# A change to a kernel

A Trainium2 kernel in raw Bass for eight cores. Each change is traced through the code before it is run; then its result is given, and at the end why.

## The inputs

From the reference program:

~~~python
kernel_name = 'mk_seq_preln_d1_jaxref_1024_e91f5b'
~~~

The reference program's inputs, by name, type and shape, before any split over the cores:

~~~text
L0_attn_x: float32 [8, 2048, 1024]
L0_attn_time_decay: float32 [1024]
L0_attn_time_first: float32 [1024]
L0_attn_time_mix_k: float32 [1, 1, 1024]
L0_attn_time_mix_v: float32 [1, 1, 1024]
L0_attn_time_mix_r: float32 [1, 1, 1024]
L0_attn_W_key: float32 [1024, 1024]
L0_attn_W_value: float32 [1024, 1024]
L0_attn_W_receptance: float32 [1024, 1024]
L0_attn_W_output: float32 [1024, 1024]
L0_ffn_router_w: float32 [1024, 16]
L0_ffn_router_bias: float32 [16]
L0_ffn_expert_gate_w: float32 [15, 1024, 512]
L0_ffn_expert_up_w: float32 [15, 1024, 512]
L0_ffn_expert_down_w: float32 [15, 512, 1024]
L0_ffn_conv_w: float32 [512, 1024, 3]
L0_ffn_shared_up_w: float32 [1024, 512]
L0_ffn_shared_down_w: float32 [512, 1024]
~~~

## The kernel

This version passes the check below. Parts that the changes do not touch are left out, as marked.

~~~python
import numpy as np
import concourse.bass as bass
import concourse.mybir as mybir
from concourse.bass_utils import run_bass_kernel_spmd
from contextlib import ExitStack
F32 = mybir.dt.float32
BF16 = mybir.dt.bfloat16
I32 = mybir.dt.int32
U32 = mybir.dt.uint32
AF = mybir.ActivationFunctionType
OP = mybir.AluOpType
AX = mybir.AxisListType
B, T, C = 8, 2048, 1024
CC = 8
NT = T // 128
NCH = 4
NU = NCH * CC
NE = 15
I = 512
ICC = 4
EPS = 1e-5
CAP = 320
NS = NE * CAP
PASSES = -(-T // CAP)
TOKTILES = [(o, min(128, CAP - o)) for o in range(0, CAP, 128)]
NTT = len(TOKTILES)
NCOL = NE * NTT
NTAB = 128 * NCOL
# ... lines 29 to 35 stand in the diff
    def __call__(self, inst, key=None):
        inst.then_inc(self.sem, 1)
        self.v += 1
        if key is not None:
# ... lines 40 to 46 stand in the diff
           ("g", s(1, 0)), ("wo", 15), ("ln2", 14), ("T2", 13), ("u", s(1, 0)),
           ("g", s(1, 1)), ("ln2", 15), ("T2", 14), ("u", s(1, 1)), ("sd", 0),
           ("g", s(1, 2)), ("T2", 15), ("sd", 1), ("u", s(1, 2)), ("lg", 3),
# ... lines 50 to 57 left out
        for ic in range(ICC):
# ... lines 59 to 65 left out
def build_one(ms, rec):
    nc = bass.Bass("TRN2", target_bir_lowering=False)
    def MS(key):
        return 1 if rec else ms[key]
# ... lines 70 to 72 left out
    wqkv_d = dram("wqkv", [CC, 128, 3 * C])
    wo_d = dram("wo", [128, CC * C])
# ... lines 75 to 80 left out
    cw_d = dram("cw", [ICC, 128, 24 * 128])
    su_d = dram("su", [128, ICC * C])
    sd_d = dram("sd", [128, ICC * C])
    rw_d = dram("rw", [128, CC * 16])
    wb_d = dram("wb_d", [len(CASTED), 128, 3 * 4096], BF16, "Internal")
    ln2_d = dram("ln2_d", [T + CAP, C], BF16, "Internal")
    l2T_d = dram("l2T_d", [NCH, 128, CC * 528], BF16, "Internal")
# ... lines 88 to 90 left out
    out_d = dram("out", [T + CAP, C], F32, "ExternalOutput")
    BASE = 16512
    pos = [BASE]
    def place(name, shape, dt, off=None):
        n = int(np.prod(shape[1:])) * (2 if dt == BF16 else 4)
        if off is None:
            off = pos[0]
            pos[0] += -(-n // 32) * 32
        return nc.alloc_sbuf_tensor_at(name, shape, dt, offset=off), off
    wqkv, o_a = place("wqkv", [128, CC, 3, CC, 128], BF16)
    mix0, o_m0 = place("mix0", [128, 3, CC, 512], BF16)
    mix1, o_m1 = place("mix1", [128, 3, CC, 512], BF16)
    mix = [mix0, mix1]
    wo, o_b = place("wo_sb", [128, CC, C], BF16)
    lnT, o_lt = place("lnT", [128, CC, 528], BF16)
    ln2T, o_l2 = place("ln2T", [128, CC, 528], BF16)
    yT0, o_y0 = place("yT0", [128, CC, 512], BF16)
    yT1, o_y1 = place("yT1", [128, CC, 512], BF16)
    yT = [yT0, yT1]
    xr0, o_x = place("xr0", [128, C], F32)
    xr1, _ = place("xr1", [128, C], F32)
    xr = [xr0, xr1]
    ln1tok, _ = place("ln1tok", [128, C], BF16)
    x1r0, o_x1 = place("x1r0", [128, C], F32)
    x1r1, _ = place("x1r1", [128, C], F32)
    x1r = [x1r0, x1r1]
    ln2tok = [place(f"ln2tok{i}", [128, C], BF16)[0] for i in range(2)]
    PQ0, o_t = place("PQ0", [128, 2, 516], F32)
    PQ1, _ = place("PQ1", [128, 2, 516], F32)
    PQ = [PQ0, PQ1]
    EV = [place(f"EV{i}", [128, 2, 512], F32)[0] for i in range(2)]
    DN, _ = place("DN", [128, 2, 512], F32)
    par, _ = place("par_sb", [128, 40], F32)
    cst, _ = place("cst_sb", [128, 80], F32)
    tri, _ = place("tri_sb", [128, 384], BF16)
    rwS, _ = place("rw_sb", [128, CC, 16], BF16)
    ewt, _ = place("ewt", [128, CC], F32)
    eut, _ = place("eut", [128, CC], F32)
    epst, _ = place("epst", [128, 1], F32)
    car, _ = place("car", [128, CC, 2], F32)
# ... lines 131 to 133 left out
    lg, _ = place("lg", [128, 4, 16], F32)
    m8, _ = place("m8", [128, 4, 8], F32)
    i8, _ = place("i8", [128, 4, 8], U32)
    oh, _ = place("oh", [128, 4, 2, 16], F32)
    ohr, _ = place("ohr", [128, 4, 2, 16], F32)
    ohb, _ = place("ohb", [128, 4, 16], BF16)
    dl, _ = place("dl", [128, 4, 20], F32)
    cnt, _ = place("cnt", [128, 16], F32)
    ssum, _ = place("ssum", [128, 4], F32)
    okt, _ = place("okt", [128, NT, 2], F32)
    kpt, _ = place("kpt", [128, NT, 2], F32)
    slt, _ = place("slt", [128, NT, 2], F32)
    ef, _ = place("ef", [128, NT, 2], F32)
    rk, _ = place("rk", [128, NT, 2], F32)
    tks, _ = place("tks", [128, NT, 2, 2], F32)
    rowi, _ = place("rowi", [128, NT, 2], I32)
    w15, _ = place("w15", [128, NT], F32)
# ... lines 151 to 161 stand in the diff
    hS = [place(f"hS{j}", [128, ICC, 512], BF16, o_y0 + 4096 * j)[0] for j in range(2)]
    hE = [place(f"hE{j}", [128, ICC, CAP], BF16, o_y1 + 2560 * j)[0] for j in range(2)]
    tabS, _ = place("tabS", [128, NCOL, 2], F32, o_y1 + 5120)
# ... lines 165 to 170 stand in the diff
    fbl, _ = place("fbl", [128, C], BF16, o_m1 + 14336)
    fbx = [place(f"fbx{j}", [128, C], F32, o_a + 4096 * j)[0] for j in range(3)]
    fidx, _ = place("fidx", [128, 2, NT], I32, o_a + 12288)
    fidx1, _ = place("fidx1", [128, NT], I32, o_a + 12416)
    fwm, _ = place("fwm", [128, NT, 2], F32, o_a + 12480)
    fz, _ = place("fz", [128, C], F32, o_a + 16384)
# ... lines 177 to 181 left out
    TRI = tri[:, 0:128]
    ONES = tri[:, 128:256]
    EYE = tri[:, 256:384]
# ... lines 185 to 196 left out
    gn = {}
    for what, a in plan:
        if what == "g":
            gn[a] = len(gn)
    with ExitStack() as st:
        sem = lambda n: st.enter_context(nc.semaphore(n))
        ps = st.enter_context(nc.psum_tensor("ps", [128, 8, 512], F32))
        pt = [ps[:, 6 + j, :].bitcast(BF16).rearrange("p (k t) -> p k t", k=CC) for j in range(2)]
        s_pe, s_dv, s_sc, s_pl = sem("s_pe"), sem("s_dv"), sem("s_sc"), sem("s_pl")
        s_par, s_cst, s_tri, s_rw, s_tk = sem("s_par"), sem("s_cst"), sem("s_tri"), sem("s_rw"), sem("s_tk")
        s_w = [sem(f"s_w{d}") for d in range(CC)]
        s_wo = sem("s_wo")
        s_x = [sem(f"s_x{i}") for i in range(2)]
        s_x0 = [sem(f"s_x0{i}") for i in range(2)]
        s_x1l = [sem(f"s_x1l{i}") for i in range(2)]
        s_x1s = [sem(f"s_x1s{i}") for i in range(2)]
        s_l2s = [sem(f"s_l2s{i}") for i in range(2)]
        s_l2T = sem("s_l2T")
        s_cw = [sem(f"s_cw{i}") for i in range(ICC)]
        s_su, s_sd = sem("s_su"), sem("s_sd")
        s_wb = [sem(f"s_wb{i}") for i in range(len(CASTED))]
        s_ew = [[sem(f"s_ew{j}_{p}") for p in range(3)] for j in range(NW)]
        s_eb = [[sem(f"s_eb{j}_{p}") for p in range(3)] for j in range(NW)]
        s_ls = [sem(f"s_ls{i}") for i in range(2)]
# ... lines 221 to 227 stand in the diff
            return e * NTT + j
        def w_here(eng, e, p):
            nth = len([f for f in range(e % NW, e + 1, NW) if (f in CASTED) == (e in CASTED)])
            eng.wait_ge((s_eb if e in CASTED else s_ew)[e % NW][p], 16 * nth)
# ... lines 232 to 234 left out
        for what, a in plan:
            if what == "sd":
                acc_order.append(("sd", a))
# ... lines 238 to 248 stand in the diff
        blk = main.enter_context(nc.Block())
        @blk.tensor
        def _(t):
            def unit(n):
                s, d, p = n // CC, n % CC, n % 2
                for b, key in enumerate(("k", "v", "r")):
                    if s == 0 and b == 0:
                        t.wait_ge(s_w[d], 16)
# ... lines 257 to 265 left out
                    for kc in range(CC):
                        mm = t.matmul(ps[:, bank, :], wqkv[:, d, b, kc, :], mix[s % 2][:, b, kc, :],
                                      start=(kc == 0), stop=(kc == CC - 1))
                    PE(mm, f"{key}{n}")
            def turn1(g):
                t.wait_ge(s_sc, MS(f"s:ln1n{g}"))
                if g >= 1:
                    t.wait_ge(s_dv, MS(f"v:l1t{g - 1}"))
                else:
                    t.wait_ge(s_tri, 16)
                for kc in range(CC):
                    mm = t.transpose(pt[0][:, kc, :], ln1tok[:, 128 * kc:128 * (kc + 1)], EYE)
                PE(mm, f"T1_{g}")
            def turn2(g):
                c, i = g // 4, g % 4
# ... lines 281 to 321 stand in the diff
                n = gn[a]
                pg = 2 * (n % 2)
                if n == 0:
                    t.wait_ge(s_sc, MS("s:e31"))
                elif n == 1:
                    t.wait_ge(s_dv, MS("v:y30"))
                else:
                    t.wait_ge(s_sc, MS(f"s:si{n - 2}"))
                if kind == "S":
                    if q == 0:
                        t.wait_ge(s_cw[ic], 16)
                    if ic == 0 and q < S_LAST:
                        t.wait_ge(s_ls[q % 2], 16 * (q // 2 + 1))
                    for kk in range(3):
                        for kc in range(CC):
                            mm = t.matmul(ps[:, pg, :], cwS[ic][:, kk * CC + kc, :], lns(q)[:, kc, 14 + kk:526 + kk],
                                          start=(kk == 0 and kc == 0), stop=(kk == 2 and kc == CC - 1))
                else:
# ... lines 340 to 345 left out
                    for kc in range(CC):
                        mm = t.matmul(ps[:, pg, 0:CAP], w_gu(q, ic, 0)[:, kc, :], xgT[q % 2][:, kc, :],
                                      start=(kc == 0), stop=(kc == CC - 1))
                PE(mm, f"g{n}")
            def up(a):
# ... lines 351 to 360 left out
                for kc in range(CC):
                    if kind == "S":
                        mm = t.matmul(ps[:, pu, :], suS[:, ic, kc, :], lns(q)[:, kc, 16:528],
                                      start=(kc == 0), stop=(kc == CC - 1))
                    else:
                        mm = t.matmul(ps[:, pu, 0:CAP], w_gu(q, ic, 1)[:, kc, :], xgT[q % 2][:, kc, :],
                                      start=(kc == 0), stop=(kc == CC - 1))
                PE(mm, f"u{n}")
            def shared_down(g):
# ... lines 370 to 376 stand in the diff
                for h in range(2):
                    for kc in range(ICC):
                        mm = t.matmul(ps[:, 4 + h, :], hS[c % 2][:, kc, 128 * i:128 * (i + 1)],
                                      sdS[:, kc, 512 * h:512 * (h + 1)], start=(kc == 0), stop=(kc == ICC - 1))
                PE(mm, f"sd{g}")
            def turn_rows(e):
                t.wait_ge(s_xg[e % 2], 16 * NTT * (e // 2 + 1))
# ... lines 384 to 392 stand in the diff
                        t.wait_ge(s_dv, MS(f"v:xt{q - 2}"))
                    for kc in range(CC):
                        mm = t.transpose(pt[q % 2][:, kc, 0:w], xg[e % 2][0:w, j, 128 * kc:128 * (kc + 1)], EYE[0:w, 0:w])
                    PE(mm, f"T{q}")
            def down(e):
                w_here(t, e, 2)
                t.wait_ge(s_dv, MS(f"v:h{gn[(('E', e), ICC - 1)]}"))
                for j, (o, w) in enumerate(TOKTILES):
                    q = ytile(e, j)
                    for h in range(2):
# ... lines 403 to 408 left out
                        for kc in range(ICC):
                            mm = t.matmul(ps[0:w, 4 + h, :], hE[e % 2][:, kc, o:o + w],
# ... lines 411 to 415 left out
            for s in range(NCH):
                for d in range(CC):
# ... lines 418 to 432 stand in the diff
                if what == "g":
                    gate(a)
                elif what == "u":
                    up(a)
# ... lines 437 to 443 stand in the diff
                    ranks(a)
                elif what == "sd":
# ... lines 446 to 451 left out
        def _(v):
# ... lines 453 to 469 left out
            def diff(s):
                if s >= 2:
                    v.wait_ge(s_pe, MS(f"t:r{8 * (s - 1) - 1}"))
                v.wait_ge(s_dv, MS(f"v:l1t{4 * s + 3}"))
# ... lines 474 to 478 left out
            def mixadd(s, b):
                settle()
                DV(v.tensor_tensor(mix[s % 2][:, b], mix[s % 2][:, b], prev, OP.add), f"x{'kvr'[b]}{s}")
# ... lines 482 to 488 stand in the diff
                d, p = n % CC, n % 2
                decay = ewt[:, d:d + 1].broadcast_to([128, 512])
# ... lines 491 to 496 stand in the diff
                v.wait_ge(s_dv, MS(f"v:ev{n}"))
                DV(v.tensor_tensor_scan(PQ[p][:, 0, 1:513], decay, EV[p][:, 0, :], car[:, d, 0:1], OP.mult, OP.add), f"P{n}")
# ... lines 499 to 504 left out
                    v.wait_ge(s_dv, MS(f"v:y{n - 1}"))
                DV(v.scalar_tensor_tensor(DN[:], EV[p][:], eut[:, d:d + 1], PQ[p][:, :, 0:512], OP.mult, OP.add), f"dn{n}")
# ... lines 507 to 523 stand in the diff
                    DV(v.max(m8[:, i, :], lg[:, i, :]))
                settle()
                for i in range(4):
                    DV(v.max_index(i8[:, i, :], m8[:, i, :], lg[:, i, :]))
                if c >= 1:
                    v.wait_ge(s_sc, MS(f"s:rex{c - 1}"))
# ... lines 530 to 538 left out
                DV(v.tensor_tensor(ohb[:], oh[:, :, 0, :], oh[:, :, 1, :], OP.add), f"oh{c}")
            def place_rows(c):
# ... lines 541 to 550 stand in the diff
                DV(v.tensor_reduce(ssum[:], dl[:, :, 0:16], AX.X, OP.add))
                v.wait_ge(s_dv, DV.v - 1)
# ... lines 553 to 579 left out
            def hmul(a):
                (kind, q), ic = a
                n = gn[a]
                v.wait_ge(s_sc, MS(f"s:si{n}"))
                v.wait_ge(s_pe, MS(f"t:u{n}"))
# ... lines 585 to 602 stand in the diff
                    q = ytile(e, j)
                    if q % 2 == 1:
                        v.wait_ge(s_pe, MS(f"t:T{q}"))
                        DV(v.tensor_copy(xgT[e % 2][:, :, o:o + w], pt[1][:, :, 0:w]), f"xt{q}")
            def yout(e):
                for j, (o, w) in enumerate(TOKTILES):
                    q = ytile(e, j)
# ... lines 610 to 616 stand in the diff
            DV(v.memset(lnT[:, :, 15:16], 0.0))
            DV(v.memset(ln2T[:, :, 0:16], 0.0), "halo")
# ... lines 619 to 629 left out
                mixmul(0, b)
                mixadd(0, b)
# ... lines 632 to 644 stand in the diff
                        if d == 3:
# ... lines 646 to 651 left out
                        if d == 6:
                            mixadd(s + 1, 1)
# ... lines 654 to 665 stand in the diff
                    place_rows(a)
                    if a == S_LAST:
# ... lines 668 to 686 left out
        def _(s_):
# ... lines 688 to 699 left out
            def first1(g):
# ... lines 701 to 706 left out
                s_.wait_ge(s_sc, SC.v)
                SC(s_.activation(scr[:, 5:6], scr[:, 1:2], AF.Copy, scale=scr[:, 4:5]))
            def stat1(g):
                s_.wait_ge(s_x[g % 2], 16 * ((g - 4) // 2 + 2))
                s_.wait_ge(s_pe, MS(f"t:T1_{g - 1}"))
                ln_stats(xr[g % 2][:], st1[g % 2], ln1tok[:])
            def norm1(g):
                s_.wait_ge(s_sc, SC.v)
                if g >= 1:
                    s_.wait_ge(s_pe, MS(f"t:T1_{g - 1}"))
# ... lines 717 to 723 stand in the diff
                    s_.wait_ge(s_pe, MS(f"t:T2_{g - 2}"))
                    s_.wait_ge(s_l2s[g % 2], 16 * (g // 2))
                ln_stats(x1r[g % 2][:], st2[g % 2], ln2tok[g % 2][:])
            def norm2(g):
                s_.wait_ge(s_sc, SC.v)
                SC(s_.activation(ln2tok[g % 2][:], x1r[g % 2][:], AF.Identity, scale=st2[g % 2][:, 4:5],
                                 bias=st2[g % 2][:, 5:6]), f"ln2n{g}")
            def land2(g):
                c, i = g // 4, g % 4
                if i == 0 and c >= 1:
                    s_.wait_ge(s_l2T, 16 * c)
                    s_.wait_ge(s_pe, MS(f"t:lg{c - 1}"))
                    s_.wait_ge(s_sc, SC.v)
                    SC(s_.activation(ln2T[:, :, 14:16], ln2T[:, :, 526:528], AF.Copy))
                if g == 0:
# ... lines 739 to 744 stand in the diff
                s_.wait_ge(s_pe, MS(f"t:k{n}"))
                SC(s_.activation(EV[n % 2][:, 1, :], ps[:, 0, :], AF.Exp), f"e{n}")
# ... lines 747 to 749 left out
            def rec_(n):
                s_.wait_ge(s_dv, MS(f"v:D{n}"))
                SC(s_.activation(ps[:, 2 + n % 2, :], ps[:, 2 + n % 2, :], AF.Ln))
                s_.wait_ge(s_sc, SC.v)
                SC(s_.activation(ps[:, 2 + n % 2, :], ps[:, 2 + n % 2, :], AF.Exp, scale=-1.0), f"rec{n}")
            def rex(c):
                s_.wait_ge(s_dv, MS(f"v:dl{c}"))
                SC(s_.activation(dl[:, :, 0:17], dl[:, :, 0:17], AF.Exp), f"rex{c}")
# ... lines 758 to 766 left out
            def land_rows(e):
                for j, (o, w) in enumerate(TOKTILES):
                    q = ytile(e, j)
                    if q % 2 == 0:
                        s_.wait_ge(s_pe, MS(f"t:T{q}"))
                        SC(s_.activation(xgT[e % 2][:, :, o:o + w], pt[0][:, :, 0:w], AF.Copy), f"xt{q}")
            def yout(e):
                for j, (o, w) in enumerate(TOKTILES):
                    q = ytile(e, j)
# ... lines 776 to 782 stand in the diff
                norm1(g)
            s_.wait_ge(s_par, 16)
            SC(s_.activation(ewt[:], par[:, 8:16], AF.Exp))
            s_.wait_ge(s_sc, SC.v)
# ... lines 787 to 790 left out
            for s in range(NCH):
                for d in range(CC):
# ... lines 793 to 826 stand in the diff
                    if a == 0:
                        for i in range(2):
                            s_.wait_ge(s_x1s[i], 16 * 8)
                            s_.wait_ge(s_l2s[i], 16 * 8)
# ... lines 831 to 835 left out
        def _(g_):
            pieces = [(k, p) for k in range(len(CASTED)) for p in range(3)]
# ... lines 838 to 841 left out
            def carry(n):
# ... lines 843 to 845 left out
                if CC <= n + 2 < NU:
                    g_.wait_ge(s_pl, MS(f"p:co{n + 2 - CC}"))
                    PL(g_.tensor_copy(PQ[p][:, :, 0:1], car[:, (n + 2) % CC, :].unsqueeze(2)), f"ci{n + 2}")
            def table(c):
                g_.wait_ge(s_dv, MS(f"v:rows{c}"))
                if c == 0:
                    g_.wait_ge(s_t0, 16)
# ... lines 853 to 856 left out
            def expert_w(e):
# ... lines 858 to 866 stand in the diff
                    else:
                        g_.wait_ge(s_pe, MS(f"t:d{ytile(e - NW, NTT - 1)}_1"))
                    g_.dma_start(wt[e % NW][:, 4096 * p:4096 * (p + 1)], ew_d[e][:, 4096 * p:4096 * (p + 1)]
                                 ).then_inc(s_ew[e % NW][p], 16)
# ... lines 871 to 877 stand in the diff
                    g_.wait_ge(s_pe, MS(f"t:T{ytile(e - 2, NTT - 1)}"))
                for j, (o, w) in enumerate(TOKTILES):
                    q = ytile(e, j)
                    g_.indirect_dma_start(xg[e % 2][0:w, j, :], None, ln2_d[:],
                                          bass.IndirectOffsetOnAxis(ap=idxS[0:w, q:q + 1], axis=0)
                                          ).then_inc(s_xg[e % 2], 16)
            def shared_add(g):
                n = acc_no("sd", g)
                if g == 0:
# ... lines 887 to 893 stand in the diff
                    q = ytile(e, j)
                    n = acc_no("dn", q)
# ... lines 896 to 929 stand in the diff
                    table(a)
                elif what == "sd":
                    shared_add(a)
                    if a == 5:
                        rows_in(0)
                        rows_in(1)
# ... lines 936 to 945 stand in the diff
        @blk.sync
        def _(sy):
            def ld_x(g):
                if g in (2, 3):
                    sy.dma_start(x1r[g - 2][:], x_d[128 * g:128 * (g + 1), :]).then_inc(s_x0[g - 2], 16)
                    return
                if g >= 4:
                    sy.wait_ge(s_sc, MS(f"s:ln1n{g - 2 if g >= 6 else g - 4}"))
                sy.dma_start(xr[g % 2][:], x_d[128 * g:128 * (g + 1), :]).then_inc(s_x[g % 2], 16)
            def ld_x1(g):
                if g < 2:
                    sy.wait_ge(s_sc, MS(f"s:ln1n{g + 2}"))
                else:
                    sy.wait_ge(s_x1s[g % 2], 16 * (g // 2))
# ... lines 960 to 973 stand in the diff
                    sy.wait_ge(s_dv, MS("v:xr3"))
                elif q == 1:
                    sy.wait_ge(s_sc, MS("s:ln1n15"))
                    sy.wait_ge(s_pe, MS("t:T1_15"))
                else:
                    sy.wait_ge(s_pe, MS(f"t:u{gn[(('S', q - 2), ICC - 1)]}"))
                sy.dma_start(lnS[q % 2][:].rearrange("p k t -> p (k t)"), l2T_d[q]).then_inc(s_ls[q % 2], 16)
            def ld_l2r(g):
# ... lines 982 to 988 stand in the diff
                    return
# ... lines 990 to 997 stand in the diff
                        sy.wait_ge(s_pe, MS(f"t:d{ytile(e - NW, NTT - 1)}_1"))
                    sy.dma_start(wt[e % NW][:, 4096 * p:4096 * (p + 1)],
                                 wb_d[CASTED.index(e)][:, 4096 * p:4096 * (p + 1)]).then_inc(s_eb[e % NW][p], 16)
            for g in range(4):
                ld_x(g)
            sy.dma_start(par[:], par_d[:]).then_inc(s_par, 16)
            sy.dma_start(cst[:], cst_d[:]).then_inc(s_cst, 16)
            sy.dma_start(tks[:].rearrange("p a b c -> p (a b c)"), tk_d[:]).then_inc(s_tk, 16)
# ... lines 1006 to 1009 left out
            sy.wait_ge(s_dv, MS("v:zero"))
            for o, w in TOKTILES:
# ... lines 1012 to 1048 stand in the diff
            ld_l2r(0)
            ld_l2r(1)
            ld_l2r(2)
# ... lines 1052 to 1058 stand in the diff
                ld_l2r(g)
            for e in range(2, NE):
                expert_w(e)
        main.close()
        def landed(eng, s_dma, n):
            eng.wait_ge(s_dma, 16 * n)
            if s_dma is s_fg:
                eng.dma_reset(range(s_dma.num, s_dma.num + 1))
            eng.sem_clear(s_dma)
# ... lines 1068 to 1181 left out
    wqkv = np.stack([rows(f32("L0_attn_W_" + n).T).reshape(128, CC, CC, 128) for n in ("key", "value", "receptance")])
# ... lines 1183 to 1209 left out
~~~

## The check

Each version is built for the chip and then run in the instruction-level simulator with its race detector on. The run must end, and the outputs must be finite and agree with the reference within bounds. A version can fail by a data race, a semaphore race, a deadlock, NaN or inf, wrong values, a read of memory that it has not written, or a refusal by the build. The simulator fills memory that was never written with NaN and refuses most reads of bytes that still belong to an earlier tile. The race detector takes semaphore waits and drains, with what follows from them, as order. Queue order serves between TensorE's matmuls and transposes, except in the row-tile case below; on another engine it does not order a compute instruction's write after an earlier compute instruction's read, whatever the distance. It also counts as data races, when nothing orders them, two engines on one PSUM bank and 32-partition quadrant, reads included; two matmuls from different row tiles of one tiling mode into one bank and quadrant; and two Pool instructions in which different Q7 cores both read or both write the same 16 partitions, the cores being counted from each operand's start partition. A wait on an engine's compute instruction covers its earlier compute instructions. Most reads of SBUF or PSUM bytes last written under another tensor's name are refused, padding included.

## Change 1, to the kernel above

~~~diff
--- before.py
+++ after.py
@@ -29,7 +29,9 @@
 S_LAST = NCH - 1
 NW = 4
 CASTED = (2, 3, 5, 6, 8, 9, 11, 12, 14)
-CAST_UNITS = [n for n in range(3, NU) if n % 3 != 1]
+CAST_UNITS = range(6, 24)
+NY = 6
+WO_AT = {1: [(0, 0)], 2: [(0, 1)], 3: [(1, 0)], 4: [(1, 1)], 5: [(2, 0), (2, 1)], 6: [(3, 0)], 7: [(3, 1)]}
 class Done:
     def __init__(self, sem, ms, px):
         self.sem, self.ms, self.px, self.v = sem, ms, px, 0
@@ -40,7 +42,7 @@
             self.ms[self.px + ":" + key] = self.v
 def stages():
     s = lambda q, ic: (("S", q), ic)
-    out = [("g", s(0, 0)), ("T2", 11), ("u", s(0, 0)), ("lg", 2),
+    out = [("ln2", 11), ("g", s(0, 0)), ("T2", 11), ("u", s(0, 0)), ("lg", 2),
            ("g", s(0, 1)), ("wo", 12), ("u", s(0, 1)), ("rk", 2),
            ("g", s(0, 2)), ("wo", 13), ("ln2", 12), ("u", s(0, 2)),
            ("g", s(0, 3)), ("wo", 14), ("ln2", 13), ("T2", 12), ("u", s(0, 3)),
@@ -151,11 +153,11 @@
     flg, _ = place("flg", [128, 1], F32)
     flg_i, _ = place("flg_i", [128, 1], I32)
     assert pos[0] <= 212863, pos[0]
-    w_off = [o_m0, o_m1, o_a, o_a + 24576]
+    w_off = [o_a + 24576, o_m1, o_m0, o_a]
     wt = [place(f"wt{j}", [128, 3 * 4096], BF16, w_off[j])[0] for j in range(NW)]
-    cwS = [place(f"cwS{ic}", [128, 24, 128], BF16, o_a + 6144 * ic)[0] for ic in range(ICC)]
-    suS, _ = place("suS", [128, ICC, CC, 128], BF16, o_a + 6144 * 4)
-    sdS, _ = place("sdS", [128, ICC, C], BF16, o_a + 6144 * 6)
+    cwS = [place(f"cwS{ic}", [128, 24, 128], BF16, o_m0 + 6144 * ic)[0] for ic in range(ICC)]
+    suS, _ = place("suS", [128, ICC, CC, 128], BF16, o_a)
+    sdS, _ = place("sdS", [128, ICC, C], BF16, o_a + 8192)
     xg = [place(f"xg{j}", [128, NTT, C], BF16, o_b + 6144 * j)[0] for j in range(2)]
     l2r = [place(f"l2r{j}", [128, C], BF16, o_b + 12288 + 2048 * j)[0] for j in range(2)]
     lnS = [place("lnS0", [128, CC, 528], BF16, o_lt)[0], place("lnS1", [128, CC, 528], BF16, o_x)[0]]
@@ -165,6 +167,7 @@
     idxS, _ = place("idxS", [128, NCOL], I32, o_y1 + 5632)
     xgT = [place(f"xgT{j}", [128, CC, CAP], BF16, o_x1 + 5120 * j)[0] for j in range(2)]
     ysb = [place(f"ysb{j}", [128, C], F32, o_t + 4096 * j)[0] for j in range(4)]
+    ysb += [place(f"ysb{4 + j}", [128, C], F32, o_x + 4096 * j)[0] for j in range(2)]
     sg = [place(f"sg{j}", [128, 512], F32, o_t + 16384 + 2048 * j)[0] for j in range(2)]
     fbs, _ = place("fbs", [128, CAP], F32, o_m1)
     fby = [place(f"fby{j}", [128, C], F32, o_m1 + 2048 + 4096 * j)[0] for j in range(3)]
@@ -221,7 +224,7 @@
         s_l2r = [sem(f"s_l2r{i}") for i in range(2)]
         s_t0, s_tb, s_tab, s_z = sem("s_t0"), sem("s_tb"), sem("s_tab"), sem("s_z")
         s_xg = [sem(f"s_xg{i}") for i in range(2)]
-        s_acc = [sem(f"s_acc{i}") for i in range(4)]
+        s_acc = [sem(f"s_acc{i}") for i in range(NY)]
         s_fg, s_fs = sem("s_fg"), sem("s_fs")
         PE, DV, SC, PL = Done(s_pe, ms, "t"), Done(s_dv, ms, "v"), Done(s_sc, ms, "s"), Done(s_pl, ms, "p")
         def ytile(e, j):
@@ -238,11 +241,13 @@
             if what == "dn":
                 acc_order += [("dn", ytile(a, j)) for j in range(NTT)]
         def ring_free(eng, n):
-            if n >= 4:
-                eng.wait_ge(s_acc[n % 4], 16 * (n // 4))
+            if n >= NY:
+                eng.wait_ge(s_acc[n % NY], 16 * (n // NY))
+            elif n >= 4:
+                eng.wait_ge(s_pe, MS(f"t:u{gn[(('S', 1), ICC - 1)]}"))
         def acc_all(eng, n):
-            for r in range(4):
-                k = (n - r + 3) // 4
+            for r in range(NY):
+                k = (n - r + NY - 1) // NY
                 if k > 0:
                     eng.wait_ge(s_acc[r], 16 * k)
         main = ExitStack()
@@ -281,41 +286,39 @@
                 t.wait_ge(s_sc, MS(f"s:ln2n{g}"))
                 if g >= 1:
                     t.wait_ge(s_sc, MS(f"s:l2t{g - 1}"))
-                if i == 0 and c >= 1:
-                    t.wait_ge(s_dv, MS(f"v:rkf{c - 1}"))
                 for kc in range(CC):
                     mm = t.transpose(pt[1][:, kc, :], ln2tok[g % 2][:, 128 * kc:128 * (kc + 1)], EYE)
                 PE(mm, f"T2_{g}")
-            def wo_tile(g):
+            def wo_half(g, h):
                 c, i = g // 4, g % 4
-                if g == 0:
+                if g == 0 and h == 0:
                     t.wait_ge(s_wo, 16)
-                if i == 0:
+                if i == 0 and h == 0:
                     t.wait_ge(s_dv, MS(f"v:y{8 * c + 7}"))
                 if g >= 1:
-                    t.wait_ge(s_dv, MS(f"v:x1_{g - 1}"))
-                for h in range(2):
-                    for kc in range(CC):
-                        mm = t.matmul(ps[:, 4 + h, :], yT[c % 2][:, kc, 128 * i:128 * (i + 1)],
-                                      wo[:, kc, 512 * h:512 * (h + 1)], start=(kc == 0), stop=(kc == CC - 1))
-                PE(mm, f"wo{g}")
+                    t.wait_ge(s_dv, MS(f"v:x1_{g - 1}_{h}"))
+                for kc in range(CC):
+                    mm = t.matmul(ps[:, 4 + h, :], yT[c % 2][:, kc, 128 * i:128 * (i + 1)],
+                                  wo[:, kc, 512 * h:512 * (h + 1)], start=(kc == 0), stop=(kc == CC - 1))
+                PE(mm, f"wo{g}_{h}")
             def logits(c):
                 if c == 0:
                     t.wait_ge(s_rw, 16)
                 t.wait_ge(s_sc, MS(f"s:l2t{4 * c + 3}"))
+                t.wait_ge(s_dv, MS(f"v:rkf{c - 1}" if c >= 1 else "v:l1t15"))
                 for i in range(4):
                     for kc in range(CC):
-                        mm = t.matmul(ps[:, 7, 16 * i:16 * (i + 1)], ln2T[:, kc, 16 + 128 * i:144 + 128 * i],
+                        mm = t.matmul(ps[:, 6, 16 * i:16 * (i + 1)], ln2T[:, kc, 16 + 128 * i:144 + 128 * i],
                                       rwS[:, kc, :], start=(kc == 0), stop=(kc == CC - 1))
                 PE(mm, f"lg{c}")
             def ranks(c):
                 t.wait_ge(s_dv, MS(f"v:oh{c}"))
                 for i in range(4):
                     for j in range(i):
-                        t.matmul(ps[:, 7, 16 * i:16 * (i + 1)], ONES, ohb[:, j, :], start=(j == 0), stop=False)
-                    t.matmul(ps[:, 7, 16 * i:16 * (i + 1)], TRI, ohb[:, i, :], start=(i == 0), stop=True)
+                        t.matmul(ps[:, 6, 16 * i:16 * (i + 1)], ONES, ohb[:, j, :], start=(j == 0), stop=False)
+                    t.matmul(ps[:, 6, 16 * i:16 * (i + 1)], TRI, ohb[:, i, :], start=(i == 0), stop=True)
                 for j in range(4):
-                    mm = t.matmul(ps[:, 7, 64:80], ONES, ohb[:, j, :], start=(j == 0), stop=(j == 3))
+                    mm = t.matmul(ps[:, 6, 64:80], ONES, ohb[:, j, :], start=(j == 0), stop=(j == 3))
                 PE(mm, f"rk{c}")
             def gate(a):
                 (kind, q), ic = a
@@ -370,7 +373,7 @@
                 c, i = g // 4, g % 4
                 if g == 0:
                     t.wait_ge(s_sd, 16)
-                    t.wait_ge(s_dv, MS("v:x1_15"))
+                    t.wait_ge(s_dv, MS("v:x1_15_1"))
                 else:
                     t.wait_ge(s_dv, MS(f"v:so{g - 1}"))
                 t.wait_ge(s_dv, MS(f"v:h{gn[(('S', c), ICC - 1)]}"))
@@ -384,9 +387,9 @@
                 for j, (o, w) in enumerate(TOKTILES):
                     q = ytile(e, j)
                     if q == 0:
-                        t.wait_ge(s_dv, MS("v:l1t15"))
+                        t.wait_ge(s_dv, MS(f"v:rkf{S_LAST}"))
                     elif q == 1:
-                        t.wait_ge(s_dv, MS(f"v:rkf{S_LAST}"))
+                        t.wait_ge(s_sc, MS("s:l2t15"))
                     elif q % 2 == 0:
                         t.wait_ge(s_sc, MS(f"s:xt{q - 2}"))
                     else:
@@ -418,15 +421,16 @@
                     unit(CC * s + d)
                     if s < S_LAST and d < 4:
                         turn1(4 * (s + 1) + d)
+                    if s >= 1:
+                        for i, h in WO_AT.get(d, []):
+                            wo_half(4 * (s - 1) + i, h)
                     if s >= 2:
-                        if d == 0:
+                        if d == 2:
                             turn2(4 * (s - 2) + 3)
-                        if d == 1:
+                        if d == 4:
                             logits(s - 2)
-                        if d == 2:
+                        if d == 5:
                             ranks(s - 2)
-                    if s >= 1 and 2 <= d <= 5:
-                        wo_tile(4 * (s - 1) + d - 2)
                     if s >= 1 and 5 <= d <= 7:
                         turn2(4 * (s - 1) + d - 5)
             for what, a in plan:
@@ -437,7 +441,8 @@
                 elif what == "T2":
                     turn2(a)
                 elif what == "wo":
-                    wo_tile(a)
+                    wo_half(a, 0)
+                    wo_half(a, 1)
                 elif what == "lg":
                     logits(a)
                 elif what == "rk":
@@ -482,7 +487,7 @@
             def y(n):
                 s, d = n // CC, n % CC
                 if d == 0 and s >= 2:
-                    v.wait_ge(s_pe, MS(f"t:wo{4 * (s - 2) + 3}"))
+                    v.wait_ge(s_pe, MS(f"t:wo{4 * (s - 2) + 3}_1"))
                 v.wait_ge(s_sc, MS(f"s:rec{n}"))
                 DV(v.tensor_tensor(yT[s % 2][:, d, :], DN[:, 0, :], ps[:, 2 + n % 2, :], OP.mult), f"y{n}")
             def wkv(n):
@@ -491,6 +496,10 @@
                 v.wait_ge(s_sc, MS(f"s:e{n}"))
                 v.wait_ge(s_pe, MS(f"t:v{n}"))
                 DV(v.tensor_tensor(EV[p][:, 0, :], EV[p][:, 1, :], ps[:, 1, :], OP.mult), f"ev{n}")
+                if n > CC:
+                    s, e = (n - 1) // CC, (n - 1) % CC
+                    for i, h in WO_AT.get(e, []) if s >= 1 else []:
+                        x1add(4 * (s - 1) + i, h)
                 if n >= 2:
                     v.wait_ge(s_pl, MS(f"p:co{n - 2}"))
                 DV(v.tensor_tensor_scan(PQ[p][:, 1, 1:513], decay, EV[p][:, 1, :], car[:, d, 1:2], OP.mult, OP.add), f"Q{n}")
@@ -507,17 +516,17 @@
                 v.wait_ge(s_sc, MS(f"s:E{n}"))
                 v.wait_ge(s_dv, MS(f"v:dn{n}"))
                 DV(v.scalar_tensor_tensor(ps[:, 2 + p, :], ps[:, 2 + p, :], 1.0, DN[:, 1, :], OP.add, OP.mult), f"D{n}")
-            def x1add(g):
-                v.wait_ge(s_pe, MS(f"t:wo{g}"))
+            def x1add(g, h):
+                half = slice(512 * h, 512 * (h + 1))
+                v.wait_ge(s_pe, MS(f"t:wo{g}_{h}"))
                 v.wait_ge(s_x1l[g % 2], 16 * (g // 2 + 1))
-                DV(v.tensor_tensor(x1r[g % 2][:], x1r[g % 2][:], ps[:, 4:6, :].rearrange("p a b -> p (a b)"), OP.add),
-                   f"x1_{g}")
+                DV(v.tensor_tensor(x1r[g % 2][:, half], x1r[g % 2][:, half], ps[:, 4 + h, :], OP.add), f"x1_{g}_{h}")
             def top2(c):
                 gs = slice(4 * c, 4 * c + 4)
                 if c == 0:
                     v.wait_ge(s_cst, 16)
                 v.wait_ge(s_pe, MS(f"t:lg{c}"))
-                DV(v.tensor_tensor(lg[:], ps[:, 7, 0:64].rearrange("p (a b) -> p a b", a=4),
+                DV(v.tensor_tensor(lg[:], ps[:, 6, 0:64].rearrange("p (a b) -> p a b", a=4),
                                    RB.unsqueeze(1).broadcast_to([128, 4, 16]), OP.add), f"lgev{c}")
                 settle()
                 for i in range(4):
@@ -541,10 +550,10 @@
                 gs = slice(4 * c, 4 * c + 4)
                 v.wait_ge(s_pe, MS(f"t:rk{c}"))
                 settle()
-                DV(v.tensor_tensor(lg[:], ps[:, 7, 0:64].rearrange("p (a b) -> p a b", a=4),
+                DV(v.tensor_tensor(lg[:], ps[:, 6, 0:64].rearrange("p (a b) -> p a b", a=4),
                                    cnt[:].unsqueeze(1).broadcast_to([128, 4, 16]), OP.add))
                 settle()
-                DV(v.tensor_tensor(cnt[:], cnt[:], ps[:, 7, 64:80], OP.add), f"rkf{c}")
+                DV(v.tensor_tensor(cnt[:], cnt[:], ps[:, 6, 64:80], OP.add), f"rkf{c}")
                 for i in range(2):
                     DV(v.tensor_tensor(ohr[:, :, i, :], oh[:, :, i, :], lg[:], OP.mult))
                 v.wait_ge(s_sc, MS(f"s:rex{c}"))
@@ -585,18 +594,18 @@
                 pu = 2 * (n % 2) + 1
                 if kind == "S":
                     if ic == 0:
-                        v.wait_ge(s_pe, MS(f"t:sd{4 * (q - 2) + 3}" if q >= 2 else "t:wo11"))
+                        v.wait_ge(s_pe, MS(f"t:sd{4 * (q - 2) + 3}" if q >= 2 else "t:wo11_1"))
                     DV(v.tensor_tensor(hS[q % 2][:, ic, :], sg[n % 2][:], ps[:, pu, :], OP.mult), f"h{n}")
                 else:
                     if ic == 0:
-                        v.wait_ge(s_pe, MS(f"t:d{ytile(q - 2, NTT - 1)}_1" if q >= 2 else "t:wo15"))
+                        v.wait_ge(s_pe, MS(f"t:d{ytile(q - 2, NTT - 1)}_1" if q >= 2 else "t:wo15_1"))
                     DV(v.tensor_tensor(hE[q % 2][:, ic, :], sg[n % 2][:, 0:CAP], ps[:, pu, 0:CAP], OP.mult), f"h{n}")
             def shared_out(g):
                 n = acc_no("sd", g)
                 v.wait_ge(s_pe, MS(f"t:sd{g}"))
                 v.wait_ge(s_l2r[g % 2], 16 * (g // 2 + 1))
                 ring_free(v, n)
-                DV(v.scalar_tensor_tensor(ysb[n % 4][:], l2r[g % 2][:], w15[:, g:g + 1],
+                DV(v.scalar_tensor_tensor(ysb[n % NY][:], l2r[g % 2][:], w15[:, g:g + 1],
                                           ps[:, 4:6, :].rearrange("p a b -> p (a b)"), OP.mult, OP.add), f"so{g}")
             def land_rows(e):
                 for j, (o, w) in enumerate(TOKTILES):
@@ -610,7 +619,7 @@
                     n = acc_no("dn", q)
                     v.wait_ge(s_pe, MS(f"t:d{q}_1"))
                     ring_free(v, n)
-                    DV(v.tensor_scalar(ysb[n % 4][0:w, 512:1024], ps[0:w, 5, :], tabS[0:w, q, 1:2], None, OP.mult),
+                    DV(v.tensor_scalar(ysb[n % NY][0:w, 512:1024], ps[0:w, 5, :], tabS[0:w, q, 1:2], None, OP.mult),
                        f"yo{q}")
             DV(v.memset(epst[:], EPS), "eps")
             DV(v.memset(ln2tok[0][:], 0.0), "zero")
@@ -632,13 +641,11 @@
             v.wait_ge(s_sc, MS("s:eu"))
             for s in range(NCH):
                 for d in range(CC):
-                    if s >= 2 and d == 2:
+                    if s >= 2 and d == 5:
                         top2(s - 2)
-                    if s >= 2 and d == 3:
+                    if s >= 2 and d == 6:
                         place_rows(s - 2)
                     wkv(CC * s + d)
-                    if s >= 1 and 3 <= d <= 6:
-                        x1add(4 * (s - 1) + d - 3)
                     if s < S_LAST:
                         if d <= 3:
                             land1(4 * (s + 1) + d)
@@ -654,12 +661,14 @@
                             mixmul(s + 1, 2)
                         if d == 7:
                             mixadd(s + 1, 2)
+            x1add(11, 1)
             y(31)
             for what, a in plan:
                 if what == "u":
                     hmul(a)
                 elif what == "wo":
-                    x1add(a)
+                    x1add(a, 0)
+                    x1add(a, 1)
                 elif what == "lg":
                     top2(a)
                 elif what == "rk":
@@ -717,7 +726,7 @@
                 SC(s_.activation(ln1tok[:], xsrc(g)[:], AF.Identity, scale=st1[g % 2][:, 4:5], bias=st1[g % 2][:, 5:6]),
                    f"ln1n{g}")
             def stat2(g):
-                s_.wait_ge(s_dv, MS(f"v:x1_{g}"))
+                s_.wait_ge(s_dv, MS(f"v:x1_{g}_1"))
                 if g == 0:
                     s_.wait_ge(s_z, 16 * NTT)
                 if g >= 2:
@@ -739,6 +748,12 @@
                     s_.wait_ge(s_dv, MS("v:halo"))
                 s_.wait_ge(s_pe, MS(f"t:T2_{g}"))
                 SC(s_.activation(ln2T[:, :, 16 + 128 * i:144 + 128 * i], pt[1], AF.Copy), f"l2t{g}")
+            def st_ln2(g):
+                s_.wait_ge(s_sc, MS(f"s:ln2n{g}"))
+                s_.dma_start(ln2_d[128 * g:128 * (g + 1), :], ln2tok[g % 2][:]).then_inc(s_l2s[g % 2], 16)
+            def st_l2T(c):
+                s_.wait_ge(s_sc, MS(f"s:l2t{4 * c + 3}"))
+                s_.dma_start(l2T_d[c], ln2T[:].rearrange("p k t -> p (k t)")).then_inc(s_l2T, 16)
             def ex_k(n):
                 if n >= 2:
                     s_.wait_ge(s_dv, MS(f"v:dn{n - 2}"))
@@ -776,7 +791,7 @@
                     n = acc_no("dn", q)
                     s_.wait_ge(s_pe, MS(f"t:d{q}_0"))
                     ring_free(s_, n)
-                    SC(s_.activation(ysb[n % 4][0:w, 0:512], ps[0:w, 4, :], AF.Copy, scale=tabS[0:w, q, 1:2]), f"y{q}")
+                    SC(s_.activation(ysb[n % NY][0:w, 0:512], ps[0:w, 4, :], AF.Copy, scale=tabS[0:w, q, 1:2]), f"y{q}")
             s_.wait_ge(s_dv, MS("v:eps"))
             for g in range(4):
                 first1(g)
@@ -793,34 +808,47 @@
                     n = CC * s + d
                     a, b = 4 * (s + 1), 4 * (s - 1)
                     ex_k(n)
+                    if s >= 2 and d == 6:
+                        rex(s - 2)
                     if s >= 1 and d in (6, 7):
                         land2(b + d - 6)
-                    if s >= 2 and d in (0, 1):
-                        land2(b - 4 + d + 2)
+                    if s >= 2 and d == 0:
+                        land2(b - 2)
+                    if s >= 2 and d == 3:
+                        land2(b - 1)
+                    if s >= 2 and d == 1:
+                        norm2(b - 1)
+                        st_ln2(b - 1)
                     if s < S_LAST and d <= 2:
                         stat1(a + 1 + d)
-                    if s >= 1 and 4 <= d <= 7:
-                        stat2(b + d - 4)
                     ex_r(n)
                     if s < S_LAST and d <= 2:
                         norm1(a + 1 + d)
-                    if s >= 1 and 4 <= d <= 7:
+                    if s >= 1 and 4 <= d <= 6:
+                        stat2(b + d - 4)
+                    rec_(n)
+                    if s >= 1 and 4 <= d <= 6:
                         norm2(b + d - 4)
+                        st_ln2(b + d - 4)
+                    if s >= 2 and d == 4:
+                        st_l2T(s - 2)
+                    if s >= 2 and d == 0:
+                        stat2(b - 1)
                     if s + 2 < NCH and d == 7:
                         stat1(a + 4)
                         norm1(a + 4)
-                    if s >= 2 and d == 2:
-                        rex(s - 2)
-                    rec_(n)
             land2(10)
             for what, a in plan:
                 if what == "g":
                     silu(a)
                 elif what == "T2":
                     land2(a)
+                    if a == 11:
+                        st_l2T(2)
                 elif what == "ln2":
                     stat2(a)
                     norm2(a)
+                    st_ln2(a)
                 elif what == "lg":
                     rex(a)
                 elif what == "T":
@@ -858,9 +886,7 @@
                 if e in CASTED:
                     return
                 for p in range(3):
-                    if e == 0:
-                        g_.wait_ge(s_pe, MS("t:r23"))
-                    elif e == 1:
+                    if e <= 1:
                         g_.wait_ge(s_pe, MS("t:r31"))
                     elif p < 2:
                         g_.wait_ge(s_pe, MS(f"t:u{gn[(('E', e - NW), 2 * p + 1)]}"))
@@ -871,7 +897,7 @@
             def rows_in(e):
                 if e == 0:
                     g_.wait_ge(s_dv, MS("v:idx"))
-                    g_.wait_ge(s_pe, MS("t:wo15"))
+                    g_.wait_ge(s_pe, MS("t:wo15_1"))
                     for i in range(2):
                         g_.wait_ge(s_l2s[i], 16 * 8)
                 if e >= 2:
@@ -887,7 +913,7 @@
                     for i in range(2):
                         g_.wait_ge(s_x1s[i], 16 * 8)
                 g_.wait_ge(s_dv, MS(f"v:so{g}"))
-                g_.dma_start(out_d[128 * g:128 * (g + 1), :], ysb[n % 4][:], accum_op=OP.add).then_inc(s_acc[n % 4], 16)
+                g_.dma_start(out_d[128 * g:128 * (g + 1), :], ysb[n % NY][:], accum_op=OP.add).then_inc(s_acc[n % NY], 16)
             def rows_add(e):
                 acc_all(g_, acc_no("dn", ytile(e, 0)))
                 for j, (o, w) in enumerate(TOKTILES):
@@ -896,34 +922,40 @@
                     g_.wait_ge(s_sc, MS(f"s:y{q}"))
                     g_.wait_ge(s_dv, MS(f"v:yo{q}"))
                     g_.indirect_dma_start(out_d[:], bass.IndirectOffsetOnAxis(ap=idxS[0:w, q:q + 1], axis=0),
-                                          ysb[n % 4][0:w, :], None, compute_op=OP.add).then_inc(s_acc[n % 4], 16)
+                                          ysb[n % NY][0:w, :], None, compute_op=OP.add).then_inc(s_acc[n % NY], 16)
             g_.dma_start(tri[:], tri_d[:]).then_inc(s_tri, 16)
-            for d in range(CC):
+            for i in range(2):
+                g_.wait_ge(s_x[i], 16)
+                g_.wait_ge(s_x0[i], 16)
+            for d in range(3):
                 g_.dma_start(wqkv[:, d].rearrange("p b k o -> p (b k o)"), wqkv_d[d]).then_inc(s_w[d], 16)
             g_.dma_start(rwS[:].rearrange("p k o -> p (k o)"), rw_d[:]).then_inc(s_rw, 16)
-            g_.dma_start(wo[:].rearrange("p k o -> p (k o)"), wo_d[:]).then_inc(s_wo, 16)
             m = 0
             for n in range(NU):
                 s, d = n // CC, n % CC
-                if n in CAST_UNITS and m < len(pieces):
+                if n + 3 < CC:
+                    g_.wait_ge(s_pe, MS(f"t:k{n}"))
+                    g_.dma_start(wqkv[:, n + 3].rearrange("p b k o -> p (b k o)"), wqkv_d[n + 3]).then_inc(s_w[n + 3], 16)
+                if n == 5:
+                    g_.dma_start(wo[:].rearrange("p k o -> p (k o)"), wo_d[:]).then_inc(s_wo, 16)
+                if n in CAST_UNITS:
                     to_bf16(m)
                     m += 1
                 if n == 24:
-                    expert_w(0)
-                if 25 <= n <= 28:
-                    g_.wait_ge(s_pe, MS(f"t:r{n - 1}"))
-                    g_.dma_start(cwS[n - 25][:].rearrange("p k o -> p (k o)"), cw_d[n - 25]).then_inc(s_cw[n - 25], 16)
-                if n == 30:
-                    g_.wait_ge(s_pe, MS("t:r29"))
+                    g_.wait_ge(s_pe, MS("t:r23"))
+                    for ic in range(ICC):
+                        g_.dma_start(cwS[ic][:].rearrange("p k o -> p (k o)"), cw_d[ic]).then_inc(s_cw[ic], 16)
+                if n == 27:
+                    g_.wait_ge(s_pe, MS("t:r26"))
                     g_.dma_start(suS[:].rearrange("p i k o -> p (i k o)"), su_d[:]).then_inc(s_su, 16)
+                    g_.dma_start(sdS[:].rearrange("p k o -> p (k o)"), sd_d[:]).then_inc(s_sd, 16)
                 if n < NU - CC:
                     carry(n)
                 elif n < NU - 2:
                     carry(n)
-                if s >= 2 and d == 4:
+                if s >= 2 and d == 7:
                     table(s - 2)
-            g_.wait_ge(s_pe, MS("t:r31"))
-            g_.dma_start(sdS[:].rearrange("p k o -> p (k o)"), sd_d[:]).then_inc(s_sd, 16)
+            expert_w(0)
             expert_w(1)
             for what, a in plan:
                 if what == "rk":
@@ -936,10 +968,11 @@
                     if m < len(pieces):
                         to_bf16(m)
                         m += 1
+                elif what == "T":
+                    if a + 2 < NE:
+                        rows_in(a + 2)
                 elif what == "dn":
                     rows_add(a)
-                    if a + 2 < NE:
-                        rows_in(a + 2)
                     if a + NW < NE:
                         expert_w(a + NW)
             acc_all(g_, len(acc_order))
@@ -960,14 +993,8 @@
                     sy.wait_ge(s_sc, MS(f"s:ln2n{g - 2}"))
                 sy.dma_start(x1r[g % 2][:], x_d[128 * g:128 * (g + 1), :]).then_inc(s_x1l[g % 2], 16)
             def st_x1(g):
-                sy.wait_ge(s_dv, MS(f"v:x1_{g}"))
+                sy.wait_ge(s_dv, MS(f"v:x1_{g}_1"))
                 sy.dma_start(out_d[128 * g:128 * (g + 1), :], x1r[g % 2][:]).then_inc(s_x1s[g % 2], 16)
-            def st_ln2(g):
-                sy.wait_ge(s_sc, MS(f"s:ln2n{g}"))
-                sy.dma_start(ln2_d[128 * g:128 * (g + 1), :], ln2tok[g % 2][:]).then_inc(s_l2s[g % 2], 16)
-            def st_l2T(c):
-                sy.wait_ge(s_sc, MS(f"s:l2t{4 * c + 3}"))
-                sy.dma_start(l2T_d[c], ln2T[:].rearrange("p k t -> p (k t)")).then_inc(s_l2T, 16)
             def ld_ls(q):
                 sy.wait_ge(s_l2T, 16 * (q + 1))
                 if q == 0:
@@ -982,7 +1009,7 @@
                 if g >= 2:
                     sy.wait_ge(s_dv, MS(f"v:so{g - 2}"))
                 else:
-                    sy.wait_ge(s_pe, MS("t:wo15"))
+                    sy.wait_ge(s_pe, MS("t:wo15_1"))
                 sy.dma_start(l2r[g % 2][:], ln2_d[128 * g:128 * (g + 1), :]).then_inc(s_l2r[g % 2], 16)
             def expert_w(e):
                 if e not in CASTED:
@@ -990,8 +1017,9 @@
                 sy.wait_ge(s_wb[CASTED.index(e)], 16 * 3)
                 for p in range(3):
                     if e < NW:
-                        sy.wait_ge(s_pe, MS("t:sd15"))
                         sy.wait_ge(s_pe, MS(f"t:u{gn[(('S', S_LAST), ICC - 1)]}"))
+                        if e == 3:
+                            sy.wait_ge(s_pe, MS("t:sd15"))
                     elif p < 2:
                         sy.wait_ge(s_pe, MS(f"t:u{gn[(('E', e - NW), 2 * p + 1)]}"))
                     else:
@@ -1012,37 +1040,35 @@
                 sy.dma_start(ln2_d[T + o:T + o + w, :], ln2tok[0][0:w, :]).then_inc(s_z, 16)
             for s in range(NCH):
                 a, b = 4 * (s + 1), 4 * (s - 1)
-                if s >= 2:
-                    st_l2T(s - 2)
-                if s == S_LAST:
-                    ld_ls(0)
-                    ld_ls(1)
                 if s < S_LAST:
                     ld_x(a + 2)
+                if s == 1:
+                    ld_x1(b)
+                if s >= 2:
+                    st_x1(b - 1)
+                if s < S_LAST:
                     ld_x(a + 3)
                 if s >= 1:
-                    ld_x1(b)
                     ld_x1(b + 1)
                 if s + 2 < NCH:
                     ld_x(a + 4)
                     ld_x(a + 5)
+                if s == S_LAST:
+                    ld_ls(0)
                 if s >= 1:
                     st_x1(b)
-                    st_ln2(b)
                     ld_x1(b + 2)
                     st_x1(b + 1)
-                    st_ln2(b + 1)
                     ld_x1(b + 3)
                     st_x1(b + 2)
-                    st_ln2(b + 2)
-                    st_x1(b + 3)
-                    st_ln2(b + 3)
-            st_l2T(2)
+                    if s < S_LAST:
+                        ld_x1(b + 4)
+            ld_ls(1)
             ld_x1(12)
+            st_x1(11)
             ld_x1(13)
             for g in range(12, 16):
                 st_x1(g)
-                st_ln2(g)
                 if g < 14:
                     ld_x1(g + 2)
             ld_ls(2)
@@ -1052,7 +1078,7 @@
             ld_l2r(3)
             ld_l2r(4)
             sy.wait_ge(s_tb, 16 * 2 * NT)
-            sy.wait_ge(s_pe, MS("t:wo15"))
+            sy.wait_ge(s_pe, MS("t:wo15_1"))
             sy.dma_start(tabS[:].rearrange("p a c -> p (a c)"),
                          tab_d[0:NTAB, :].rearrange("(p a) c -> p (a c)", p=128)).then_inc(s_tab, 16)
             for g in range(5, NT):
~~~

### Trace

1. Hunks, in order.
- Constants: `CAST_UNITS` becomes 6..23, plus `NY = 6` and `WO_AT`; the plan gains `("ln2", 11)` first.
- Layout: wt0..3 at o_a+24576, o_m1, o_m0, o_a; cwS at o_m0; suS and sdS at o_a; two more `ysb` at o_x.
- `s_acc` and the output ring go from 4 to 6 slots.
- PE: `wo_half(g, h)` on bank 4+h; logits and ranks move from bank 7 to bank 6; T waits swapped; new loop order.
- DVE: `x1add` by halves inside `wkv`; top2 at d=5, place_rows at d=6.
- ACT: `st_ln2` and `st_l2T` move here; `rec_`, `rex` and norms are reordered.
- Pool: paced weight loads; cw/su/sd loads moved; `rows_in(a+2)` moves to "T".
- Sync: stores removed, x1 loads reordered.

2. Layout. Does cwS overwrite a live mix0? mix0 is 3·8·512·2 = 24576 bytes and cwS is 4·6144 = 24576. Even s uses mix0, so unit 23 is its last reader, and the load follows `g_.wait_ge(s_pe, MS("t:r23"))`. suS (8192) and sdS (8192) fill o_a..o_a+16384. Each wqkv d takes 6144 bytes, so that is d=0..2, last read by units 24..26; `t:r26` closes it. wt0 covers d=4..7 and wt1 covers mix1: both wait `t:r31`. wt2 covers cwS: sync waits for the last S `u`, which PE issues after the last S gate. wt3 covers suS and sdS: `if e == 3` adds `t:sd15`. All ordered.

3. Extra ysb slots. lnS1 is 8·528·2 = 8448 bytes at o_x, so ysb4 and ysb5 lie in it. Only q=1 uses lnS1 (q=3 needs no load: `q < S_LAST`). `ring_free` for n=4,5 waits for `u` of (S,1), ICC-1, after which no S,1 gate or up reads lnS1. Could that hang DVE? `sd4` itself needs h(S,1,3), which needs the same `u`. `so4` writes all 1024 columns before Pool's DMA reads them. For n=6 the wait is s_acc[0] ≥ 16, and for n=11 s_acc[5] ≥ 16. `acc_all` counts (n-r+5)//6, the indices below n congruent to r. Consistent.

4. Bank 6. `pt[0]` is bank 6, so logits now share it with T1. T1_15 is issued at s=2, d=3, and DVE reads it as l1t15 after wkv(19). `logits(0)` at d=4 waits `v:l1t15`. `ranks(0)` waits oh0, issued after the lgev0 read. `logits(1)` waits rkf0, which as a later DVE instruction covers both bank reads. T tile 0 waits rkf3; tile 1 in bank 7 waits l2t15, the last ACT reader. T2's dropped rkf wait guarded bank 7 against logits that no longer go there. Groups in bank 6 run one after another to completion, so a later start clears no open sum. No collision.

5. PE/DVE/ACT cycle at s=1. After unit 13, PE does wo(2,0) and wo(2,1), needing x1_1_0 (wkv 12) and x1_1_1 (wkv 13, after ev13). ev13 needs only e13 and v13, both already issued, so PE is released. ACT at n=13 issues ex_k, ex_r, stat2(1) (waits x1_1_1), then rec13; D13 needs E13, already issued. x1add(2,·) in wkv(14) needs ld_x1(2), which needs st_x1(0) and ln2n0; ln2n0 is at ACT n=12. x1add(3,0) in wkv(15) needs ln2n1, at n=13. No cycle here.

6. The crossing into s=2, and the last trip. x1add(3,1) runs in wkv(16); sync does ld_x(14), st_x1(3), ld_x(15), ld_x1(5). ld_x(15) also needs ln1n13 (ACT n=16), before stat1(15) at n=18. ld_x1(4) was issued at the end of s=1, needing ln2n2 (n=14). stat2(3) is at n=16, norm2(3) at n=17, T2_3 after unit 18, land2(3) at n=19, then logits(0) after unit 20. At s=3, wkv(31) adds (11,0), and `x1add(11, 1)` follows the loop; `("ln2", 11)` then supplies ln2n11 for T2_11 and for ld_x1(13). Counts for x1l[1]: loads 1,3,5,7,9,11 give 96, as x1add(11) asks.

7. Routing at n=21..22. top2(0) precedes wkv(21) and needs lg0. place_rows(0) precedes wkv(22) and waits rk0 and rex0. rex0 follows ex_k(22), which needs k22; PE reaches unit 22 after wo(6,1) (x1_5_1 in wkv 21), ranks(0) (oh0) and T2_4 (ln2n4 at n=20). All of those precede place_rows on DVE. Pool's table(0) at n=23 waits rows0 afterwards. This closes.

8. Stores on ACT. `st_ln2` waits ln2n{g}; ln2tok is reused behind T2_{g-2} and s_l2s 16·(g//2). `st_l2T(0)` at n=20 follows l2t3; land2(4) at n=22 waits s_l2T ≥ 16 and lg0 before overwriting ln2T. `ld_ls(0)` waits 16; the second store starts only after land2(4) saw 16, so no other increment can supply it. Likewise Pool's new s_x waits: ld_x(4) follows ln1n0, which follows s_x ≥ 16.

9. Pool. Loads 3..7 wait k0..k4; k3 needs s_w[3], issued at n=0, so pacing cannot block itself. Casts: 18 of 27 in the loop, 9 left for sixteen "sd" items. `rows_in(a+2)` waits for the last T tile of a, which frees xg; those waits depend only on earlier plan items, and T 0 must already follow sd 5, where rows_in(0) is issued. The body of to_bf16 and the full plan tail are left out.

10. Names and half buffers. yT0 reuse at y(16) waits wo3_1, issued at s=1, d=7; hS waits wo11_1, hE and tabS wo15_1. x1add takes one PSUM operand and one SBUF operand, which is legal on VectorE. The new local `s, e` in wkv would matter only if an unseen line of wkv read them.

11. Weighing: no fault follows from the printed lines. The riskiest new access is logits in bank 6 beside T1, closed by `"v:l1t15"` and rkf. Next is the cross-engine order around wo halves, closed by x1add standing right after ev. The forecast is a pass, with the unseen lines as the remaining doubt.

Verdict before the run: it passes the check (chance of passing: 77 in 100).

### Result

The version passed the check. It also gave the right result on a Trainium2 chip.

## Why change 1 passed

A near version deadlocked:

~~~text
DeadlockException: Deadlock detected!
simulate(): machine quiescent with 5 timeline(s) still parked — deadlock:
  Core 0: ACT waits for PE, PE waits for DVE, DVE waits for ACT.
  The program has branches, so an instruction said to be still to come may never run.
  Core 0: ACT is stuck at I-6518 (EventSemaphore, just before kernel.py:700): s_pe (Sem100) is 74 and must be >= 75. PE I-846 (Matmult, kernel.py:284) would add 1, but comes 8 instructions after I-838, where PE is stuck; 396 more instructions would add to it.
[cut]
~~~

From that version to this one:

~~~diff
--- before.py
+++ after.py
@@ -279,6 +279,4 @@
                 else:
                     t.wait_ge(s_tri, 16)
-                if g == 12:
-                    t.wait_ge(s_dv, MS("v:rkf0"))
                 for kc in range(CC):
                     mm = t.transpose(pt[0][:, kc, :], ln1tok[:, 128 * kc:128 * (kc + 1)], EYE)
@@ -308,5 +306,5 @@
                     t.wait_ge(s_rw, 16)
                 t.wait_ge(s_sc, MS(f"s:l2t{4 * c + 3}"))
-                t.wait_ge(s_dv, MS(f"v:l1t{min(4 * c + 15, 15)}"))
+                t.wait_ge(s_dv, MS(f"v:rkf{c - 1}" if c >= 1 else "v:l1t15"))
                 for i in range(4):
                     for kc in range(CC):
@@ -811,4 +809,6 @@
                     a, b = 4 * (s + 1), 4 * (s - 1)
                     ex_k(n)
+                    if s >= 2 and d == 6:
+                        rex(s - 2)
                     if s >= 1 and d in (6, 7):
                         land2(b + d - 6)
@@ -827,6 +827,4 @@
                     if s >= 1 and 4 <= d <= 6:
                         stat2(b + d - 4)
-                    if s >= 2 and d == 6:
-                        rex(s - 2)
                     rec_(n)
                     if s >= 1 and 4 <= d <= 6:
~~~

The tight place is bank 6, now shared by the T1 transposes, logits and ranks. T1_12 is issued after unit 16, `logits(0)` after unit 20, `ranks(0)` after unit 21. So `turn1` may wait for nothing that comes from ranks. The order belongs in `logits`: `"v:rkf{c - 1}" if c >= 1 else "v:l1t15"`.

The near version put `v:rkf0` before T1_12. PE then stops there, while rkf0 needs ranks(0), later on PE's own queue. The message fits: PE I-846, eight instructions past the stop, matches the eight transposes. ACT, likely in `stat1(13)`, waits for T1_12. DVE likely waits in wkv(16) for E16, which ACT issues after `stat1(13)`.

A second cycle lay behind the first (not run). At n=22 the near version put `rex(0)` after `stat2(6)`, which waits x1_6_1. That add stands in wkv(22), behind `place_rows(0)`, which waits rex0. In this version `rex(s - 2)` follows `ex_k(n)`, so ACT issues it first.

The rule comes from the code, with the message showing the result: engines wait in queue order, so a wait whose producer stands later on the same queue, directly or through another engine, never ends.

The trace in hindsight. Steps 4 and 7 decided it: step 4 orders bank 6 by `v:l1t15` and rkf, and step 7 places rex0 directly after `ex_k(22)`. Step 7 does not say that `stat2(6)` comes after rex0 or why that matters. The result settles the doubt in step 9 about the plan tail and the to_bf16 body, and step 10's about unseen lines of wkv. Resting on left-out lines, among others: step 3 (`lns(q)` for q=3), step 7 (where dl0 is issued), step 8 (ln1n0 waiting for s_x) and step 9.

To carry over. When a change moves a PSUM bank or a wait between stages of a software-pipelined kernel, check that each wait's producer does not need a later instruction of the waiting queue, following the chain through the other engines.
